# A change to a kernel

A Trainium2 kernel in raw Bass. Each change is traced through the code before it is run; then its result is given, and at the end why.

## The inputs

From the reference program:

~~~python
kernel_name = 'mk_adaln_ffn_d2_seqx_r8_21e392'
~~~

The reference program's inputs, by name, type and shape:

~~~text
x: float32 [128, 32, 512]
cond_128: float32 [128, 128]
fside_S_0: float32 [32]
L0_cond_weight: float32 [32, 8, 9]
L0_cond_c_weight: float32 [32, 128]
L0_ffn_W_base: float32 [512, 512]
L0_ffn_b_base: float32 [512]
L0_ffn_W_router: float32 [8, 512]
L0_ffn_A: float32 [8, 16, 512]
L0_ffn_B: float32 [8, 512, 16]
L1_cond_W0: float32 [128, 128]
L1_cond_b0: float32 [128]
L1_cond_W1: float32 [128, 128]
L1_cond_b1: float32 [128]
L1_cond_W2: float32 [128, 8]
L1_cond_b2: float32 [8]
L1_cond_weight: float32 [8, 32, 32, 1]
L1_cond_bias_k: float32 [8, 32]
L1_ffn_W_base: float32 [512, 512]
L1_ffn_b_base: float32 [512]
L1_ffn_W_router: float32 [8, 512]
L1_ffn_A: float32 [8, 16, 512]
L1_ffn_B: float32 [8, 512, 16]
~~~

## The kernel

This version passes the check below. Lines that stand in the diff are not repeated here, as marked.

~~~python
# ... lines 1 to 3 stand in the diff
F32 = mybir.dt.float32
F32R = mybir.dt.float32r
U32 = mybir.dt.uint32
ALU = mybir.AluOpType
ACT = mybir.ActivationFunctionType
AX = mybir.AxisListType
P = 128
N, C, D = 128, 32, 512
# ... lines 12 to 29 stand in the diff
        def sb(name, shape, dt=F32):
            return ctx.enter_context(nc.sbuf_tensor(name, shape, dt))
        def bank(name):
# ... lines 33 to 40 stand in the diff
        base_raw1 = sb("base_raw1", [P, KT, D])
        base_raws = [base_raw, base_raw1]
        base_w = [sb(f"base_w{y}", [P, 2, KT, D], F32R) for y in range(2)]
# ... lines 44 to 74 stand in the diff
        mix_part = [sb(f"mix_part{p}", [P, P], F32R) for p in range(2)]
        y1 = sb("y1", [P, D])
        yT = [[sb(f"yT{y}_{p}", [P, KT, P], F32R) for p in range(2)] for y in range(2)]
        res = sb("res", [P, D])
        ar_lo = [sb(f"ar_lo{y}", [P, AR]) for y in range(2)]
        ar = [sb(f"ar{y}", [P, AR]) for y in range(2)]
        top = [sb(f"top{y}", [P, 8]) for y in range(2)]
        top_i = [sb(f"top_i{y}", [P, 8], U32) for y in range(2)]
        top_f = [sb(f"top_f{y}", [P, 2]) for y in range(2)]
        ratio = [sb(f"ratio{y}", [P, 1]) for y in range(2)]
        denom = [sb(f"denom{y}", [P, 1]) for y in range(2)]
        wts = [sb(f"wts{y}", [P, 2]) for y in range(2)]
        gates = [sb(f"gates{y}", [P, 3, E]) for y in range(2)]
        hw = [sb(f"hw{y}", [P, ER]) for y in range(2)]
        hwT = [[sb(f"hwT{y}_{p}", [P, P], F32R) for p in range(2)] for y in range(2)]
        ps_conv, ps_t0, ps_mix, ps_t1 = bank("ps_conv"), bank("ps_t0"), bank("ps_mix"), bank("ps_t1")
        ps_out = [bank("ps_out0"), bank("ps_out1")]
        ps_ar = [bank("ps_ar0"), bank("ps_ar1")]
# ... lines 93 to 106 stand in the diff
        for n in ["ar", "arlo", "top", "ratio", "hw", "hwt", "hwh", "hwl", "yh", "yl", "b", "route"]:
            s[n] = [sem(f"s_{n}{y}") for y in range(2)]
        def need(eng, semaphore, value):
            if isinstance(value, int) and value <= 0:
                return
            eng.wait_ge(semaphore, value)
        def stages(eng, step):
            def at(t):
                step(t, lambda k: 0 <= t + k < TILES)
            for t in range(-1, 3):
                at(t)
            with eng.Fori(3, TILES - 2) as t:
# ... lines 119 to 144 stand in the diff
            sp.dma_start(bias[1][:, :], d["bias1"]).then_inc(l_bias[1], 16)
            def step(t, has):
                if has(0) and has(1):
                    load_tok(t + 1)
                if has(0) and has(2):
                    load_x(t + 2)
                if has(-2):
                    sp.wait_ge(s["out"], t - 1)
                    sp.dma_start(d["out"][t - 2], res[:, :]).then_inc(stored, 16)
            stages(sp, step)
            sp.wait_ge(stored, 16 * TILES)
        @block.tensor
        def _(pe):
            mm = nc.tensor.matmul
            def conv(t):
                if isinstance(t, int) and t == 0:
                    pe.wait_ge(conv_w_hi, 1)
# ... lines 162 to 186 stand in the diff
                       skip_group_check=True)
                pe.wait_ge(s["yl"][y], t + 1)
                for k in range(KT):
                    last = mm(ps_ar[y][:, 0:AR], yT[y][LO][:, k, :], ar_w[y][:, k, HI, :],
                              start=False, stop=(k == KT - 1), skip_group_check=True)
                last.then_inc(s["ar"][y], 1)
            def base_product(y, t, half):
                if half == 0:
                    if isinstance(t, int) and t == 0:
                        pe.wait_ge(w_hi[y], 2)
                        pe.wait_ge(w_lo[y], 2)
                    need(pe, s["x1"] if y == 0 else s["out"], t)
                for k in range(half * KT // 2, (half + 1) * KT // 2):
                    for n, (dp, wp) in enumerate(SPLITS):
                        mm(ps_out[y][:, :], yT[y][dp][:, k, :], base_w[y][:, wp, k, :],
# ... lines 202 to 208 stand in the diff
                    pe.wait_ge(w_lo[y], 3)
                pe.wait_ge(s["hwh"][y], t + 1)
                for n, (dp, wp) in enumerate(SPLITS):
                    if dp == LO:
                        pe.wait_ge(s["hwl"][y], t + 1)
                    last = mm(ps_out[y][:, :], hwT[y][dp][:, :], lb_w[y][:, wp, :],
                              start=False, stop=(n == len(SPLITS) - 1))
                last.then_inc(s["b"][y], 1)
            def mix_product(t):
                need(pe, s["y1"], t)
                for p, q in ((s["x1h"], s["mh"]), (s["x1l"], s["ml"])):
                    pe.wait_ge(p, t + 1)
                    pe.wait_ge(q, t + 1)
                for n, (dp, wp) in enumerate(SPLITS):
# ... lines 223 to 246 stand in the diff
                                  start=True, stop=True)
                    last.then_inc(mixk_mm, 1)
            def step(t, has):
                if has(0):
                    ar_product(0, t)
                if has(-2):
                    b_product(1, t - 2)
                if has(-1):
                    mix_product(t - 1)
# ... lines 256 to 262 stand in the diff
                if has(-1):
# ... lines 264 to 280 stand in the diff
            stages(pe, step)
        @block.scalar
# ... lines 283 to 304 stand in the diff
                act.wait_ge(l_base[y], 16)
# ... lines 306 to 319 stand in the diff
            def second_half(y, t):
                act.wait_ge(s["ar"][y], t + 1)
                need(act, s["hw"][y], t)
                copy(ar_lo[y][:, :], ps_ar[y][:, AR:2 * AR]).then_inc(s["arlo"][y], 1)
            def exp_ratio(y, t):
                act.wait_ge(s["top"][y], t + 1)
                nc.scalar.activation(ratio[y][:, :], top[y][:, 0:1], ACT.Exp, scale=-1.0,
                                     bias=top[y][:, 1:2]).then_inc(s["ratio"][y], 1)
            def turned_hw(y, t):
                act.wait_ge(s["hwt"][y], t + 1)
                need(act, s["b"][y], t)
                copy(hwT[y][HI][:, :], ps_ar[y][:, HWT]).then_inc(s["hwh"][y], 1)
            def step(t, has):
# ... lines 333 to 338 stand in the diff
                    nc.scalar.activation(y1[:, :], ps_mix[:, :], ACT.Identity,
                                         bias=mix_bias[:, bass.ds(t - 1, 1)]).then_inc(s["y1"], 1)
                    act.wait_ge(s["t1"], t)
                    need(act, s["b"][1], t - 1)
                    copy(yT[1][HI][:, :, :].rearrange("p a b -> p (a b)"), ps_t1[:, :]).then_inc(s["yh"][1], 1)
# ... lines 344 to 350 stand in the diff
                if has(-1):
                    second_half(1, t - 1)
                    exp_ratio(1, t - 1)
                if has(0):
                    act.wait_ge(s["x1"], t + 1)
                    need(act, s["mix"], t)
                    copy(x1_part[HI][:, :], x1[:, :]).then_inc(s["x1h"], 1)
                if has(2):
                    split_x(t + 2)
# ... lines 360 to 400 stand in the diff
                v.tensor_copy(att_mT[:, :], ps_t1[0:SPT * E, 0:N]).then_inc(mlp_dve, 1)
# ... lines 402 to 413 stand in the diff
                    dve.wait_ge(s["route"][y], t * LINKS + n)
                dve.wait_ge(s["arlo"][y], t + 1)
                link(v.tensor_tensor(ar[y][:, ER:AR], ps_ar[y][:, ER:AR], ar_lo[y][:, ER:AR], ALU.add))
# ... lines 417 to 422 stand in the diff
                link(v.max_index(top_i[y][:, :], top[y][:, :], ar[y][:, ER:AR]))
                done(3)
                link(v.reciprocal(wts[y][:, 0:1], denom[y][:, :]))
                done(4)
                link(v.tensor_copy(top_f[y][:, :], top_i[y][:, 0:2]))
# ... lines 428 to 438 stand in the diff
                v.tensor_tensor(hw[y][:, :].rearrange("p (e r) -> p e r", e=E),
                                ar[y][:, 0:ER].rearrange("p (e r) -> p e r", e=E),
                                gates[y][:, 2, :].unsqueeze(2).to_broadcast([P, E, R]),
                                ALU.mult).then_inc(s["hw"][y], 1)
# ... lines 443 to 456 stand in the diff
                        yT[1][HI][:, :, :].rearrange("p a b -> p (a b)").bitcast(F32)).then_inc(s["yl"][1], 1)
# ... lines 458 to 489 stand in the diff
                    low_weights(1)
            stages(dve, step)
        @block.gpsimd
        def _(pool):
# ... lines 494 to 500 stand in the diff
                    split_x(0)
                if has(-1):
                    if isinstance(t, int) and t == 1:
                        pool.wait_ge(l_bias[1], 16)
                    need(pool, s["out"], t - 1)
                    pool.wait_ge(s["x1"], t)
                    g.tensor_tensor(x1b[:, :], x1[:, :], bias[1][:, :], ALU.add).then_inc(s["x1b"], 1)
                if has(0):
                    if isinstance(t, int) and t == 0:
                        pool.wait_ge(l_bias[0], 16)
                    pool.wait_ge(tok_loaded, 16 * (t + 1))
                    need(pool, s["x1"], t)
                    g.tensor_tensor(xb[:, :], x_tok[:, :], bias[0][:, :], ALU.add).then_inc(s["xb"], 1)
                    pool.wait_ge(s["mh"], t + 1)
                    g.tensor_tensor(mix_part[LO][:, :],
                                    mix[:, bass.ds(t * SPT, SPT), :].rearrange("p a b -> p (a b)"),
                                    mix_part[HI][:, :].bitcast(F32), ALU.subtract).then_inc(s["ml"], 1)
                    pool.wait_ge(s["x1h"], t + 1)
                    g.tensor_tensor(x1_part[LO][:, :], x1[:, :], x1_part[HI][:, :].bitcast(F32),
                                    ALU.subtract).then_inc(s["x1l"], 1)
                if has(2):
                    split_x(t + 2)
            stages(pool, step)
def kernel(**inputs):
    import numpy as np
    import concourse.bacc as bacc
# ... lines 527 to 545 stand in the diff
    for j in range(SPT):
        kern[j, :, :, j, :] = wk
        bk[j, :, j, :] = i["L1_cond_bias_k"]
    def weights(layer, order):
        wb, a, r, b = (i[f"L{layer}_ffn_{n}"] for n in ("W_base", "A", "W_router", "B"))
        ar = np.concatenate([a.reshape(ER, D).T, r.T], axis=1)
        return {
            f"base{layer}": order(wb.T), f"ar{layer}": order(ar),
            f"lb{layer}": b.transpose(0, 2, 1).reshape(ER, D),
# ... lines 555 to 576 stand in the diff
    d = {k: nc.dram_tensor(f"in_{k}", a.shape, F32, kind="ExternalInput").ap() for k, a in arrays.items()}
    d["out"] = nc.dram_tensor("out", (TILES, P, D), F32, kind="ExternalOutput").ap()
    build(nc, d)
    r = run(nc, [{f"in_{k}": a for k, a in arrays.items()}], core_ids=[0])
    return r.results[0]["out"].reshape(N, C, D)
~~~

## The check

Each version is built for the chip and then run in the instruction-level simulator with its race detector on. The run must end, and the outputs must be finite and agree with the reference within bounds. A version can fail by a data race, a semaphore race, a deadlock, NaN or inf, wrong values, a read of memory that it has not written, or a refusal by the build. The simulator fills memory that was never written with NaN and refuses most reads of bytes that still belong to an earlier tile.

## Change 1, to the kernel above

~~~diff
--- before.py
+++ after.py
@@ -1,3 +1,4 @@
+import numpy as np
 import concourse.bass as bass
 from concourse import mybir
 from contextlib import ExitStack
@@ -12,18 +13,25 @@
 SPT = P // C
 TILES = N // SPT
 TAPS, GROUPS = 9, 4
-PH = 4
+PH = 8
 NB = D // PH
-NBP = NB + 2
-SHIFTS = 3
+NBP = NB + 1
+SHIFTS = 2
+HALVES = 2
+CH = C // HALVES
+HP = P // 2
 KT = D // P
 E, R = 8, 16
 ER = E * R
 AR = ER + E
 SCALING = 2.0
 HI, LO = 0, 1
+PAIRS = [0, 2, 1, 3]
+YH = [4, 1]
 SPLITS = [(HI, HI), (HI, LO), (LO, HI)]
 LINKS = 9
+PACK = {"condT": N, "cw": HALVES * P, "W0": P, "W1": P, "W2": E, "side": HALVES, "b0": 1, "b1": 1,
+        "b2": E, "ident": P, "iota": E, "own": SPT * E}
 def build(nc, d):
     ctx = ExitStack()
     with ctx:
@@ -33,8 +41,8 @@
             return ctx.enter_context(nc.psum_tensor(name, [P, 512], F32))
         def sem(name):
             return ctx.enter_context(nc.semaphore(name))
-        conv_raw = sb("conv_raw", [P, SHIFTS, P])
-        conv_w = sb("conv_w", [P, 2, SHIFTS, P], F32R)
+        conv_raw = sb("conv_raw", [P, HALVES, SHIFTS, P])
+        conv_w = sb("conv_w", [P, 2, HALVES, SHIFTS, P], F32R)
         base_raw = sb("base_raw", [P, KT, D])
         ar_raw = [sb(f"ar_raw{y}", [P, KT, AR]) for y in range(2)]
         lb_raw = [sb(f"lb_raw{y}", [P, D]) for y in range(2)]
@@ -44,31 +52,25 @@
         ar_w = [sb(f"ar_w{y}", [P, KT, 2, AR], F32R) for y in range(2)]
         lb_w = [sb(f"lb_w{y}", [P, 2, D], F32R) for y in range(2)]
         bias = [sb(f"bias{y}", [P, D]) for y in range(2)]
-        ident = sb("ident", [P, P])
-        iota = sb("iota", [P, E])
-        condT = sb("condT", [P, N])
-        cw_sb = sb("cw_sb", [P, P])
-        side_sb = sb("side_sb", [P, 1])
-        conv_bias = sb("conv_bias", [P, N])
-        w01 = sb("w01", [P, 2, P])
-        w2_sb = sb("w2_sb", [P, E])
-        b01 = sb("b01", [P, 2])
-        b2_sb = sb("b2_sb", [P, E])
+        pack = sb("pack", [P, sum(PACK.values())])
+        at = dict(zip(PACK, np.cumsum([0, *PACK.values()])))
+        condT, cw_sb, w0_sb, w1_sb, w2_sb, side_sb, b0_sb, b1_sb, b2_sb, ident, iota, own = (
+            pack[:, int(at[k]):int(at[k]) + n] for k, n in PACK.items())
+        conv_bias = sb("conv_bias", [P, HALVES, N])
         hid = sb("hid", [P, 2, N])
         att = sb("att", [P, 4, E])
         att_s = sb("att_s", [P, 4])
-        own = sb("own", [P, SPT, E])
         att_m = sb("att_m", [P, SPT, E])
         att_mT = sb("att_mT", [SPT * E, N])
         kern_sb = sb("kern_sb", [SPT * E, C, P])
         bk_sb = sb("bk_sb", [SPT * E, P])
         mix = sb("mix", [P, N, C])
         mix_bias = sb("mix_bias", [P, TILES])
-        x_raw = sb("x_raw", [P, SPT, NBP])
-        x_part = [sb(f"x_part{p}", [P, SPT, NBP], F32R) for p in range(2)]
+        x_raw = sb("x_raw", [P, HALVES, SPT, NBP])
+        x_part = [sb(f"x_part{p}", [P, HALVES, SPT, NBP], F32R) for p in range(2)]
         x_tok = sb("x_tok", [P, D])
         xb = sb("xb", [P, D])
-        y0 = sb("y0", [P, SPT, NB])
+        y0 = sb("y0", [P, HALVES, SPT, NB])
         x1 = sb("x1", [P, D])
         x1b = sb("x1b", [P, D])
         x1_part = [sb(f"x1_part{p}", [P, D], F32R) for p in range(2)]
@@ -93,14 +95,15 @@
         HWT = slice(2 * AR, 2 * AR + P)
         l_conv, l_base, l_ar, l_lb, l_bias = sem("l_conv"), [sem("l_base0"), sem("l_base1")], \
             [sem("l_ar0"), sem("l_ar1")], [sem("l_lb0"), sem("l_lb1")], [sem("l_bias0"), sem("l_bias1")]
-        l_const, l_cond, l_mlp, l_kern = sem("l_const"), sem("l_cond"), sem("l_mlp"), sem("l_kern")
+        l_pack, l_kern = sem("l_pack"), sem("l_kern")
         x_loaded, tok_loaded, stored = sem("x_loaded"), sem("tok_loaded"), sem("stored")
         conv_w_hi, conv_w_lo = sem("conv_w_hi"), sem("conv_w_lo")
         w_hi = [sem("w_hi0"), sem("w_hi1")]
         w_lo = [sem("w_lo0"), sem("w_lo1")]
         cb_mm, cb_ready = sem("cb_mm"), sem("cb_ready")
         mlp_mm, mlp_act, mlp_dve = sem("mlp_mm"), sem("mlp_act"), sem("mlp_dve")
-        mixk_mm, mixk_ready, mixb_ready = sem("mixk_mm"), sem("mixk_ready"), sem("mixb_ready")
+        mixk_mm, mixb_ready = sem("mixk_mm"), sem("mixb_ready")
+        mixk_ready = [sem("mixk_ready0"), sem("mixk_ready1")]
         names = ["xh", "xl", "xb", "conv", "y0", "t0", "x1", "x1h", "x1l", "x1b", "mh", "ml",
                  "mix", "y1", "t1", "out"]
         s = {n: sem("s_" + n) for n in names}
@@ -119,26 +122,34 @@
                 step(t, lambda k: True)
             for t in range(TILES - 2, TILES + 2):
                 at(t)
+        def quarter(part, hi, sample):
+            rows, tokens = slice(hi * HP, (hi + 1) * HP), slice(sample * HP, (sample + 1) * HP)
+            return (yT[0][part][rows, :, tokens].rearrange("p k (m o) -> p k m o", o=CH),
+                    ps_t0[tokens, :].rearrange("p (m l o) -> p l m o", m=SPT, l=PH)[:, hi * KT:(hi + 1) * KT])
+        def mixing_group(q):
+            return (mix[:, :, 4 * q:4 * q + 4],
+                    (ps_mix, ps_out[1])[q % 2][:, :].rearrange("p (c n) -> p n c", c=4))
         block = ctx.enter_context(nc.Block())
         @block.sync
         def _(sp):
             def load_x(t):
                 need(sp, s["xh"], t)
                 need(sp, s["xl"], t)
-                sp.dma_start(x_raw[:, :, :], d["x_phase"][t]).then_inc(x_loaded, 16)
+                sp.dma_start(x_raw[:, :, :, :], d["x_phase"][t]).then_inc(x_loaded, 16)
             def load_tok(t):
                 need(sp, s["xb"], t)
                 sp.dma_start(x_tok[:, :], d["x_tok"][t]).then_inc(tok_loaded, 16)
-            sp.dma_start(conv_raw[:, :, :], d["conv_w"]).then_inc(l_conv, 16)
+            sp.dma_start(pack[:, :], d["pack"]).then_inc(l_pack, 16)
+            sp.dma_start(conv_raw[:, :, :, :], d["conv_w"]).then_inc(l_conv, 16)
             load_x(0)
+            sp.dma_start(kern_sb[:, :, :], d["kern"]).then_inc(l_kern, 16)
+            sp.dma_start(bk_sb[:, :], d["bk"]).then_inc(l_kern, 16)
             sp.dma_start(ar_raw[0][:, :, :], d["ar0"]).then_inc(l_ar[0], 16)
             sp.dma_start(base_raws[0][:, :, :], d["base0"]).then_inc(l_base[0], 16)
             sp.dma_start(lb_raw[0][:, :], d["lb0"]).then_inc(l_lb[0], 16)
             sp.dma_start(bias[0][:, :], d["bias0"]).then_inc(l_bias[0], 16)
             load_tok(0)
             load_x(1)
-            sp.dma_start(kern_sb[:, :, :], d["kern"]).then_inc(l_kern, 16)
-            sp.dma_start(bk_sb[:, :], d["bk"]).then_inc(l_kern, 16)
             sp.dma_start(ar_raw[1][:, :, :], d["ar1"]).then_inc(l_ar[1], 16)
             sp.dma_start(base_raws[1][:, :, :], d["base1"]).then_inc(l_base[1], 16)
             sp.dma_start(lb_raw[1][:, :], d["lb1"]).then_inc(l_lb[1], 16)
@@ -162,25 +173,35 @@
                     pe.wait_ge(conv_w_lo, 1)
                 need(pe, s["y0"], t)
                 pe.wait_ge(s["xh"], t + 1)
-                pairs = [(shift, dp, wp) for dp, wp in SPLITS for shift in range(SHIFTS)]
-                for n, (shift, dp, wp) in enumerate(pairs):
-                    if n == 2 * SHIFTS:
-                        pe.wait_ge(s["xl"], t + 1)
-                    last = mm(ps_conv[:, :], conv_w[:, wp, shift, :], x_part[dp][:, :, shift:shift + NB],
-                              start=(n == 0), stop=(n == len(pairs) - 1))
+                for h in range(HALVES):
+                    for n, (dp, wp) in enumerate(SPLITS):
+                        if h == 0 and dp == LO:
+                            pe.wait_ge(s["xl"], t + 1)
+                        for shift in range(SHIFTS):
+                            last = mm(ps_conv[:, h * SPT * NB:(h + 1) * SPT * NB], conv_w[:, wp, h, shift, :],
+                                      x_part[dp][:, h, :, shift:shift + NB], start=(n == 0 and shift == 0),
+                                      stop=(n == len(SPLITS) - 1 and shift == SHIFTS - 1))
                 last.then_inc(s["conv"], 1)
-            def turn(y, src, dst, ready, free, done, t):
-                need(pe, free, t)
-                pe.wait_ge(ready, t + 1)
+            def turn0(t):
+                need(pe, s["yl"][0], t)
+                pe.wait_ge(s["y0"], t + 1)
+                for pair in range(SPT // 2):
+                    for h in range(HALVES):
+                        k = pair * HALVES + h
+                        last = nc.tensor.transpose(ps_t0[:, k * P:(k + 1) * P], y0[:, h, 2 * pair:2 * pair + 2, :], ident)
+                last.then_inc(s["t0"], 1)
+            def turn1(t):
+                need(pe, s["yl"][1], t)
+                pe.wait_ge(s["y1"], t + 1)
                 for k in range(KT):
-                    last = nc.tensor.transpose(dst[:, k * P:(k + 1) * P], src[:, k * P:(k + 1) * P], ident[:, :])
-                last.then_inc(done, 1)
+                    last = nc.tensor.transpose(ps_t1[:, k * P:(k + 1) * P], y1[:, k * P:(k + 1) * P], ident)
+                last.then_inc(s["t1"], 1)
             def ar_product(y, t):
                 if isinstance(t, int) and t == 0:
                     pe.wait_ge(w_hi[y], 1)
                     pe.wait_ge(w_lo[y], 1)
                 need(pe, s["hwl"][y], t)
-                pe.wait_ge(s["yh"][y], t + 1)
+                pe.wait_ge(s["yh"][y], (t + 1) * YH[y])
                 for k in range(KT):
                     mm(ps_ar[y][:, 0:2 * AR], yT[y][HI][:, k, :],
                        ar_w[y][:, k, :, :].rearrange("p a b -> p (a b)"), start=(k == 0), stop=False,
@@ -202,7 +223,7 @@
                            start=(k == 0 and n == 0), stop=False)
             def turn_hw(y, t):
                 pe.wait_ge(s["hw"][y], t + 1)
-                nc.tensor.transpose(ps_ar[y][:, HWT], hw[y][:, :], ident[:, :]).then_inc(s["hwt"][y], 1)
+                nc.tensor.transpose(ps_ar[y][:, HWT], hw[y][:, :], ident).then_inc(s["hwt"][y], 1)
             def b_product(y, t):
                 if isinstance(t, int) and t == 0:
                     pe.wait_ge(w_hi[y], 3)
@@ -223,24 +244,25 @@
                     last = mm(ps_mix[:, :], mix_part[wp][:, :], x1_part[dp][:, :],
                               start=(n == 0), stop=(n == len(SPLITS) - 1))
                 last.then_inc(s["mix"], 1)
-            pe.wait_ge(l_cond, 48)
-            mm(ps_mix[:, 0:N], cw_sb[:, :], condT[:, :], start=True, stop=True).then_inc(cb_mm, 1)
-            pe.wait_ge(l_mlp, 96)
-            mm(ps_t1[:, 0:N], w01[:, 0, :], condT[:, :], start=True, stop=True).then_inc(mlp_mm, 1)
+            pe.wait_ge(l_pack, 16)
+            for h in range(HALVES):
+                last = mm(ps_mix[:, h * N:(h + 1) * N], cw_sb[:, h * P:(h + 1) * P], condT, start=True, stop=True)
+            last.then_inc(cb_mm, 1)
+            mm(ps_t1[:, 0:N], w0_sb, condT, start=True, stop=True).then_inc(mlp_mm, 1)
             pe.wait_ge(mlp_act, 1)
-            mm(ps_t1[:, N:2 * N], w01[:, 1, :], hid[:, 0, :], start=True, stop=True).then_inc(mlp_mm, 1)
+            mm(ps_t1[:, N:2 * N], w1_sb, hid[:, 0, :], start=True, stop=True).then_inc(mlp_mm, 1)
             pe.wait_ge(mlp_act, 2)
-            mm(ps_t1[:, 2 * N:2 * N + E], hid[:, 1, :], w2_sb[:, :], start=True, stop=True).then_inc(mlp_mm, 1)
+            mm(ps_t1[:, 2 * N:2 * N + E], hid[:, 1, :], w2_sb, start=True, stop=True).then_inc(mlp_mm, 1)
             def mixing_setup():
                 pe.wait_ge(mlp_dve, 4)
                 nc.tensor.transpose(ps_t1[0:SPT * E, 0:N], att_m[:, :, :].rearrange("p a b -> p (a b)"),
-                                    ident[:, :]).then_inc(mlp_mm, 1)
+                                    ident).then_inc(mlp_mm, 1)
                 pe.wait_ge(mlp_dve, 5)
                 pe.wait_ge(l_kern, 32)
                 mm(ps_t1[:, N:2 * N], bk_sb[:, :], att_mT[:, :], start=True, stop=True).then_inc(mlp_mm, 1)
                 for q in range(C // 4):
                     if q >= 2:
-                        pe.wait_ge(mixk_ready, q - 1)
+                        pe.wait_ge(mixk_ready[q % 2], q // 2)
                     ps = (ps_mix, ps_out[1])[q % 2]
                     for c in range(4):
                         last = mm(ps[:, c * N:(c + 1) * N], kern_sb[:, 4 * q + c, :], att_mT[:, :],
@@ -256,7 +278,7 @@
                 if has(0):
                     base_product(0, t, 0)
                 if has(-1):
-                    turn(1, y1, ps_t1, s["y1"], s["yl"][1], s["t1"], t - 1)
+                    turn1(t - 1)
                 if has(0):
                     base_product(0, t, 1)
                     turn_hw(0, t)
@@ -264,17 +286,14 @@
                     ar_product(1, t - 1)
                 if has(0):
                     b_product(0, t)
-                if isinstance(t, int) and t == 0:
-                    mixing_setup()
                 if has(1):
                     conv(t + 1)
                 if has(-1):
                     base_product(1, t - 1, 0)
                 if has(1):
-                    if isinstance(t, int) and t == -1:
-                        pe.wait_ge(l_const, 48)
-                    turn(0, y0[:, :, :].rearrange("p a b -> p (a b)"), ps_t0, s["y0"], s["yl"][0],
-                         s["t0"], t + 1)
+                    turn0(t + 1)
+                if isinstance(t, int) and t == -1:
+                    mixing_setup()
                 if has(-1):
                     base_product(1, t - 1, 1)
                     turn_hw(1, t - 1)
@@ -283,22 +302,10 @@
         def _(act):
             def copy(dst, src):
                 return nc.scalar.activation(dst, src, ACT.Copy)
-            act.dma_start(condT[:, :], d["condT"]).then_inc(l_cond, 16)
-            act.dma_start(cw_sb[:, :], d["cw"]).then_inc(l_cond, 16)
-            act.dma_start(side_sb[:, :], d["side"]).then_inc(l_cond, 16)
-            act.dma_start(w01[:, 0, :], d["W0"]).then_inc(l_mlp, 16)
-            act.dma_start(w01[:, 1, :], d["W1"]).then_inc(l_mlp, 16)
-            act.dma_start(w2_sb[:, :], d["W2"]).then_inc(l_mlp, 16)
-            act.dma_start(b01[:, 0:1], d["b0"]).then_inc(l_mlp, 16)
-            act.dma_start(b01[:, 1:2], d["b1"]).then_inc(l_mlp, 16)
-            act.dma_start(b2_sb[:, :], d["b2"]).then_inc(l_mlp, 16)
-            act.dma_start(ident[:, :], d["ident"]).then_inc(l_const, 16)
-            act.dma_start(iota[:, :], d["iota"]).then_inc(l_const, 16)
-            act.dma_start(own[:, :, :], d["own"]).then_inc(l_const, 16)
             def split_x(t):
                 act.wait_ge(x_loaded, 16 * (t + 1))
                 need(act, s["conv"], t)
-                copy(x_part[HI][:, :, :], x_raw[:, :, :]).then_inc(s["xh"], 1)
+                copy(x_part[HI][:, :, :, :], x_raw[:, :, :, :]).then_inc(s["xh"], 1)
             def split_weights(y):
                 act.wait_ge(l_ar[y], 16)
                 copy(ar_w[y][:, :, HI, :], ar_raw[y][:, :, :]).then_inc(w_hi[y], 1)
@@ -306,14 +313,14 @@
                 copy(base_w[y][:, HI, :, :], base_raws[y][:, :, :]).then_inc(w_hi[y], 1)
                 act.wait_ge(l_lb[y], 16)
                 copy(lb_w[y][:, HI, :], lb_raw[y][:, :]).then_inc(w_hi[y], 1)
+            act.wait_ge(l_pack, 16)
+            act.wait_ge(mlp_mm, 1)
+            nc.scalar.activation(hid[:, 0, :], ps_t1[:, 0:N], ACT.Gelu, bias=b0_sb).then_inc(mlp_act, 1)
             act.wait_ge(l_conv, 16)
-            copy(conv_w[:, HI, :, :], conv_raw[:, :, :]).then_inc(conv_w_hi, 1)
+            copy(conv_w[:, HI, :, :, :], conv_raw[:, :, :, :]).then_inc(conv_w_hi, 1)
+            act.wait_ge(mlp_mm, 2)
+            nc.scalar.activation(hid[:, 1, :], ps_t1[:, N:2 * N], ACT.Gelu, bias=b1_sb).then_inc(mlp_act, 1)
             split_x(0)
-            for n in range(2):
-                act.wait_ge(mlp_mm, n + 1)
-                nc.scalar.activation(hid[:, n, :], ps_t1[:, n * N:(n + 1) * N], ACT.Gelu,
-                                     bias=b01[:, n:n + 1]).then_inc(mlp_act, 1)
-            split_weights(0)
             act.wait_ge(mlp_dve, 2)
             nc.scalar.activation(att[:, 1, :], att[:, 0, :], ACT.Exp, bias=att_s[:, 0:1],
                                  accum_out=att_s[:, 1:2]).then_inc(mlp_act, 1)
@@ -333,6 +340,8 @@
                 if has(0):
                     second_half(0, t)
                     exp_ratio(0, t)
+                    if isinstance(t, int) and t == 0:
+                        split_weights(1)
                 if has(-1):
                     act.wait_ge(s["mix"], t)
                     need(act, s["t1"], t - 1)
@@ -344,7 +353,8 @@
                 if has(0):
                     turned_hw(0, t)
                     if isinstance(t, int) and t == 0:
-                        act.wait_ge(mixk_ready, C // 4)
+                        act.wait_ge(mixk_ready[0], C // 8)
+                        act.wait_ge(mixk_ready[1], C // 8)
                     need(act, s["mix"], t)
                     copy(mix_part[HI][:, :], mix[:, bass.ds(t * SPT, SPT), :].rearrange("p a b -> p (a b)")
                          ).then_inc(s["mh"], 1)
@@ -360,41 +370,52 @@
                 if has(1):
                     act.wait_ge(s["t0"], t + 2)
                     need(act, s["b"][0], t + 1)
-                    copy(yT[0][HI][:, :, :].rearrange("p l (j o) -> p l j o", o=C),
-                         ps_t0[:, :].rearrange("p (j l o) -> p l j o", j=SPT, l=PH)).then_inc(s["yh"][0], 1)
+                    for sample in range(2):
+                        for hi in range(2):
+                            dst, src = quarter(HI, hi, sample)
+                            copy(dst, src).then_inc(s["yh"][0], 1)
+                if isinstance(t, int) and t == -1:
+                    split_weights(0)
+                    for q in range(1, C // 4, 2):
+                        act.wait_ge(mixk_mm, q + 1)
+                        copy(*mixing_group(q)).then_inc(mixk_ready[1], 1)
                 if has(-1):
                     turned_hw(1, t - 1)
-                if isinstance(t, int) and t == 0:
-                    split_weights(1)
             stages(act, step)
         @block.vector
         def _(dve):
             v = nc.vector
             def low(dst, src, hi):
                 return v.tensor_tensor(dst, src, hi, ALU.subtract)
-            def low_weights(y):
+            def low_weights(y, between=lambda n: None):
                 dve.wait_ge(w_hi[y], 1)
                 low(ar_w[y][:, :, LO, :], ar_raw[y][:, :, :], ar_w[y][:, :, HI, :].bitcast(F32)).then_inc(w_lo[y], 1)
+                between(0)
                 dve.wait_ge(w_hi[y], 2)
                 low(base_w[y][:, LO, :, :], base_raws[y][:, :, :],
                     base_w[y][:, HI, :, :].bitcast(F32)).then_inc(w_lo[y], 1)
+                between(1)
                 dve.wait_ge(w_hi[y], 3)
                 low(lb_w[y][:, LO, :], lb_raw[y][:, :], lb_w[y][:, HI, :].bitcast(F32)).then_inc(w_lo[y], 1)
             dve.wait_ge(conv_w_hi, 1)
-            low(conv_w[:, LO, :, :], conv_raw[:, :, :], conv_w[:, HI, :, :].bitcast(F32)).then_inc(conv_w_lo, 1)
+            low(conv_w[:, LO, :, :, :], conv_raw[:, :, :, :],
+                conv_w[:, HI, :, :, :].bitcast(F32)).then_inc(conv_w_lo, 1)
             dve.wait_ge(cb_mm, 1)
-            v.tensor_scalar(conv_bias[:, :], ps_mix[:, 0:N], side_sb[:, 0:1], None, ALU.add).then_inc(cb_ready, 1)
+            dve.wait_ge(l_pack, 16)
+            for h in range(HALVES):
+                v.tensor_scalar(conv_bias[:, h, :].rearrange("p (t q a) -> p t a q", q=2, a=2),
+                                ps_mix[:, h * N:(h + 1) * N].rearrange("p (t a q) -> p t a q", q=2, a=2),
+                                side_sb[:, h:h + 1], None, ALU.add).then_inc(cb_ready, 1)
             def softmax_setup():
                 dve.wait_ge(mlp_mm, 3)
-                v.tensor_tensor(att[:, 0, :], ps_t1[:, 2 * N:2 * N + E], b2_sb[:, :], ALU.add).then_inc(mlp_dve, 1)
+                v.tensor_tensor(att[:, 0, :], ps_t1[:, 2 * N:2 * N + E], b2_sb, ALU.add).then_inc(mlp_dve, 1)
                 dve.wait_ge(mlp_dve, 1)
                 v.tensor_reduce(att_s[:, 0:1], att[:, 0, :], AX.X, ALU.max, negate=True).then_inc(mlp_dve, 1)
                 dve.wait_ge(mlp_act, 3)
                 v.reciprocal(att_s[:, 2:3], att_s[:, 1:2]).then_inc(mlp_dve, 1)
                 dve.wait_ge(mlp_dve, 3)
-                dve.wait_ge(l_const, 48)
                 v.scalar_tensor_tensor(out=att_m[:, :, :], in0=att[:, 1:2, :].to_broadcast([P, SPT, E]),
-                                       scalar=att_s[:, 2:3], in1=own[:, :, :], op0=ALU.mult,
+                                       scalar=att_s[:, 2:3], in1=own.rearrange("p (j e) -> p j e", e=E), op0=ALU.mult,
                                        op1=ALU.mult).then_inc(mlp_dve, 1)
             def mixing_setup():
                 dve.wait_ge(mlp_mm, 4)
@@ -402,12 +423,10 @@
                 dve.wait_ge(mlp_mm, 5)
                 v.tensor_reduce(mix_bias[:, :], ps_t1[:, N:2 * N].rearrange("p (t j) -> p t j", j=SPT),
                                 AX.X, ALU.add).then_inc(mixb_ready, 1)
-                for q in range(C // 4):
-                    dve.wait_ge(mixk_mm, q + 1)
-                    ps = (ps_mix, ps_out[1])[q % 2]
-                    v.tensor_copy(mix[:, :, 4 * q:4 * q + 4],
-                                  ps[:, :].rearrange("p (c n) -> p n c", c=4)).then_inc(mixk_ready, 1)
-            def route(y, t):
+            def mixing_copy(q):
+                dve.wait_ge(mixk_mm, q + 1)
+                v.tensor_copy(*mixing_group(q)).then_inc(mixk_ready[0], 1)
+            def route(y, t, meanwhile, before_last):
                 def link(instruction):
                     instruction.then_inc(s["route"][y], 1)
                 def done(n):
@@ -417,6 +436,7 @@
                 done(1)
                 link(v.tensor_tensor(ar[y][:, 0:ER], ps_ar[y][:, 0:ER], ar_lo[y][:, 0:ER], ALU.add))
                 v.max(top[y][:, :], ar[y][:, ER:AR]).then_inc(s["top"][y], 1)
+                meanwhile()
                 dve.wait_ge(s["ratio"][y], t + 1)
                 link(v.tensor_scalar(denom[y][:, :], ratio[y][:, :], 1.0 / SCALING, 1.0 / SCALING,
                                      ALU.mult, ALU.add))
@@ -428,11 +448,12 @@
                 done(5)
                 link(v.tensor_tensor(wts[y][:, 1:2], ratio[y][:, :], wts[y][:, 0:1], ALU.mult))
                 done(6)
-                v.tensor_scalar(gates[y][:, 0, :], iota[:, :], top_f[y][:, 0:1], wts[y][:, 0:1],
+                v.tensor_scalar(gates[y][:, 0, :], iota, top_f[y][:, 0:1], wts[y][:, 0:1],
                                 ALU.is_equal, ALU.mult)
                 done(7)
-                link(v.tensor_scalar(gates[y][:, 1, :], iota[:, :], top_f[y][:, 1:2], wts[y][:, 1:2],
+                link(v.tensor_scalar(gates[y][:, 1, :], iota, top_f[y][:, 1:2], wts[y][:, 1:2],
                                      ALU.is_equal, ALU.mult))
+                before_last()
                 done(8)
                 link(v.tensor_tensor(gates[y][:, 2, :], gates[y][:, 0, :], gates[y][:, 1, :], ALU.add))
                 done(9)
@@ -443,14 +464,40 @@
             def turned_hw(y, t):
                 dve.wait_ge(s["hwh"][y], t + 1)
                 low(hwT[y][LO][:, :], ps_ar[y][:, HWT], hwT[y][HI][:, :].bitcast(F32)).then_inc(s["hwl"][y], 1)
+            def result(t):
+                dve.wait_ge(s["b"][1], t + 1)
+                dve.wait_ge(s["x1b"], t + 1)
+                need(dve, stored, t * 16)
+                v.tensor_tensor(res[:, :], ps_out[1][:, :], x1b[:, :], ALU.add).then_inc(s["out"], 1)
+            def middle(t):
+                dve.wait_ge(s["b"][0], t + 1)
+                dve.wait_ge(s["xb"], t + 1)
+                need(dve, s["x1h"], t)
+                need(dve, s["x1l"], t)
+                need(dve, s["x1b"], t)
+                v.tensor_tensor(x1[:, :], ps_out[0][:, :], xb[:, :], ALU.add).then_inc(s["x1"], 1)
+            def conv_out(t):
+                if isinstance(t, int) and t == 0:
+                    dve.wait_ge(cb_ready, HALVES)
+                dve.wait_ge(s["conv"], t + 1)
+                need(dve, s["t0"], t)
+                v.tensor_tensor(y0[:, :, :, :], ps_conv[:, :].rearrange("p (h j b) -> p h j b", h=HALVES, j=SPT),
+                                conv_bias[:, :, bass.ds(t * SPT, SPT)].unsqueeze(3)
+                                .to_broadcast([P, HALVES, SPT, NB]), ALU.add).then_inc(s["y0"], 1)
             def step(t, has):
-                if has(0):
-                    route(0, t)
-                if has(-2):
-                    dve.wait_ge(s["b"][1], t - 1)
-                    dve.wait_ge(s["x1b"], t - 1)
-                    need(dve, stored, (t - 2) * 16)
-                    v.tensor_tensor(res[:, :], ps_out[1][:, :], x1b[:, :], ALU.add).then_inc(s["out"], 1)
+                def meanwhile0():
+                    if has(-2):
+                        result(t - 2)
+                def meanwhile1():
+                    if has(0):
+                        middle(t)
+                def before_last1():
+                    if has(1):
+                        conv_out(t + 1)
+                if has(0):
+                    route(0, t, meanwhile0, lambda: None)
+                else:
+                    meanwhile0()
                 if has(-1):
                     dve.wait_ge(s["yh"][1], t)
                     low(yT[1][LO][:, :, :].rearrange("p a b -> p (a b)"), ps_t1[:, :],
@@ -458,32 +505,24 @@
                 if has(0):
                     turned_hw(0, t)
                 if has(-1):
-                    route(1, t - 1)
-                if has(0):
-                    dve.wait_ge(s["b"][0], t + 1)
-                    dve.wait_ge(s["xb"], t + 1)
-                    need(dve, s["x1h"], t)
-                    need(dve, s["x1l"], t)
-                    need(dve, s["x1b"], t)
-                    v.tensor_tensor(x1[:, :], ps_out[0][:, :], xb[:, :], ALU.add).then_inc(s["x1"], 1)
-                if isinstance(t, int) and t == 0:
+                    route(1, t - 1, meanwhile1, before_last1)
+                else:
+                    meanwhile1()
+                    before_last1()
+                if isinstance(t, int) and t == -1:
+                    softmax_setup()
                     mixing_setup()
                 if has(1):
-                    if isinstance(t, int) and t == -1:
-                        dve.wait_ge(cb_ready, 1)
-                    dve.wait_ge(s["conv"], t + 2)
-                    need(dve, s["t0"], t + 1)
-                    v.tensor_tensor(y0[:, :, :], ps_conv[:, :].rearrange("p (j b) -> p j b", j=SPT),
-                                    conv_bias[:, bass.ds((t + 1) * SPT, SPT)].unsqueeze(2).to_broadcast([P, SPT, NB]),
-                                    ALU.add).then_inc(s["y0"], 1)
-                    if isinstance(t, int) and t == -1:
-                        low_weights(0)
-                        softmax_setup()
-                    dve.wait_ge(s["yh"][0], t + 2)
-                    low(yT[0][LO][:, :, :].rearrange("p l (j o) -> p l j o", o=C),
-                        ps_t0[:, :].rearrange("p (j l o) -> p l j o", j=SPT, l=PH),
-                        yT[0][HI][:, :, :].rearrange("p l (j o) -> p l j o", o=C).bitcast(F32)
-                        ).then_inc(s["yl"][0], 1)
+                    for sample in range(2):
+                        dve.wait_ge(s["yh"][0], (t + 1) * YH[0] + 2 * sample + 2)
+                        for hi in range(2):
+                            dst, src = quarter(LO, hi, sample)
+                            last = low(dst, src, quarter(HI, hi, sample)[0].bitcast(F32))
+                    last.then_inc(s["yl"][0], 1)
+                if isinstance(t, int) and t == -1:
+                    mixing_copy(0)
+                    low_weights(0, lambda n: mixing_copy(2 * n + 2))
+                    mixing_copy(6)
                 if has(-1):
                     turned_hw(1, t - 1)
                 if isinstance(t, int) and t == 0:
@@ -494,7 +533,7 @@
             g = nc.gpsimd
             def split_x(t):
                 pool.wait_ge(s["xh"], t + 1)
-                g.tensor_tensor(x_part[LO][:, :, :], x_raw[:, :, :], x_part[HI][:, :, :].bitcast(F32),
+                g.tensor_tensor(x_part[LO][:, :, :, :], x_raw[:, :, :, :], x_part[HI][:, :, :, :].bitcast(F32),
                                 ALU.subtract).then_inc(s["xl"], 1)
             def step(t, has):
                 if isinstance(t, int) and t == -1:
@@ -527,19 +566,21 @@
     from concourse.bass_utils import run_bass_kernel_spmd as run
     i = {k: np.asarray(v) for k, v in inputs.items()}
     x = i["x"]
-    xp = np.zeros((TILES, C, PH, SPT, NBP), x.dtype)
-    xp[..., 1:NB + 1] = x.reshape(TILES, SPT, C, NB, PH).transpose(0, 2, 4, 1, 3)
+    lead = TAPS // 2
+    xp = np.zeros((TILES, SPT, HALVES, CH, NBP, PH), x.dtype)
+    xp.reshape(TILES, SPT, HALVES, CH, NBP * PH)[..., lead:lead + D] = x.reshape(TILES, SPT, HALVES, CH, D)
+    xp = xp.transpose(0, 3, 5, 2, 1, 4)[..., PAIRS, :]
     w = i["L0_cond_weight"]
-    cw = np.zeros((C, PH, SHIFTS, PH, C), w.dtype)
+    cw = np.zeros((CH, PH, HALVES, SHIFTS, PH, CH), w.dtype)
     cg = C // GROUPS
     for sh in range(SHIFTS):
         for pi in range(PH):
             for po in range(PH):
-                k = PH * (sh - 1) + pi - po + TAPS // 2
+                k = PH * sh + pi - po
                 if 0 <= k < TAPS:
-                    for q in range(GROUPS):
-                        at = slice(q * cg, (q + 1) * cg)
-                        cw[at, pi, sh, po, at] = w[at, :, k].T
+                    for g in range(GROUPS):
+                        h, q = divmod(g * cg, CH)
+                        cw[q:q + cg, pi, h, sh, po, q:q + cg] = w[g * cg:(g + 1) * cg, :, k].T
     wk = i["L1_cond_weight"][..., 0]
     kern = np.zeros((SPT, E, C, SPT, C), wk.dtype)
     bk = np.zeros((SPT, E, SPT, C), wk.dtype)
@@ -555,22 +596,27 @@
             f"bias{layer}": np.tile(i[f"L{layer}_ffn_b_base"], (P, 1)),
         }
     f = np.float32
-    arrays = {
-        "x_phase": xp.reshape(TILES, P, SPT, NBP),
-        "x_tok": x.reshape(TILES, P, D),
-        "conv_w": cw.reshape(P, SHIFTS, P),
-        **weights(0, lambda a: a.reshape(P, KT, -1)),
-        **weights(1, lambda a: a.reshape(KT, P, -1).transpose(1, 0, 2)),
+    halves = lambda a: np.concatenate([np.tile(a[..., h * CH:(h + 1) * CH], PH) for h in range(HALVES)], -1)
+    pack = {
         "condT": i["cond_128"].T,
-        "cw": np.tile(i["L0_cond_c_weight"].T, (1, PH)),
-        "side": np.tile(i["fside_S_0"], PH)[:, None],
+        "cw": halves(i["L0_cond_c_weight"].T),
         "W0": i["L1_cond_W0"], "W1": i["L1_cond_W1"], "W2": i["L1_cond_W2"],
+        "side": halves(i["fside_S_0"]).reshape(HALVES, P).T,
         "b0": i["L1_cond_b0"][:, None], "b1": i["L1_cond_b1"][:, None],
         "b2": np.tile(i["L1_cond_b2"], (P, 1)),
-        "kern": kern.reshape(SPT * E, C, P), "bk": bk.reshape(SPT * E, P),
         "ident": np.eye(P, dtype=f),
         "iota": np.tile(np.arange(E, dtype=f), (P, 1)),
-        "own": np.repeat(np.tile(np.eye(SPT, dtype=f), (P // SPT, 1)), E, axis=1).reshape(P, SPT, E),
+        "own": np.repeat(np.tile(np.eye(SPT, dtype=f), (P // SPT, 1)), E, axis=1),
+    }
+    assert {k: a.shape[1] for k, a in pack.items()} == PACK
+    arrays = {
+        "x_phase": xp.reshape(TILES, P, HALVES, SPT, NBP),
+        "x_tok": x.reshape(TILES, P, D),
+        "conv_w": cw.reshape(P, HALVES, SHIFTS, P),
+        **weights(0, lambda a: a.reshape(NB, 2, KT, -1).transpose(1, 0, 2, 3).reshape(P, KT, -1)),
+        **weights(1, lambda a: a.reshape(KT, P, -1).transpose(1, 0, 2)),
+        "pack": np.concatenate(list(pack.values()), axis=1),
+        "kern": kern.reshape(SPT * E, C, P), "bk": bk.reshape(SPT * E, P),
     }
     arrays = {k: np.ascontiguousarray(a) for k, a in arrays.items()}
     nc = bacc.Bacc("TRN2", target_bir_lowering=False, num_devices=1)
~~~

### Trace

1. Hunks in order.
- Constants: PH 8, NB 64, NBP 65, SHIFTS 2, HALVES 2, CH 16, HP 64, `PAIRS`, `YH`, `PACK`.
- Buffers: `conv_raw`, `conv_w`, `x_raw`, `x_part`, `y0` and `conv_bias` gain a halves axis. Twelve constant tiles become views of `pack`.
- Semaphores: `l_pack` replaces `l_const`, `l_cond`, `l_mlp`; `mixk_ready` becomes a pair.
- Helpers `quarter` and `mixing_group`; SP load order; `conv`; `turn` becomes `turn0`/`turn1`; `ar_product` waits `(t+1)*YH[y]`.
- PE prologue; `mixing_setup` moves to t = -1.
- ACT: loads removed, prologue reordered, `split_weights(1)` earlier, four quarter copies, odd mixing copies.
- DVE: `low_weights` callbacks, route callbacks, `result`/`middle`/`conv_out`, setup at t = -1.
- Pool: 4-D `split_x`. Host: new layouts and `pack`.

2. Pack. The widths are 128+256+128+128+8+2+1+1+8+128+8+32 = 828. The unpacked names follow the order of `PACK`, and `cumsum` starts at 0. The host dictionary has the same keys and widths, so its assert holds. PE, ACT and DVE each execute `wait_ge(l_pack, 16)` before any view is read, and one DMA feeds that semaphore. SBUF growth is about 2.5 KiB in a total near 150 KiB.

3. Convolution values. `xp` puts x at padded index 4..515 of 520 = 65*8. Its partition is c*8+pi after the transpose, as in `cw`. Output d = 8b+po and tap k need padded index 8b+po+k = 8(b+sh)+pi, so k = 8*sh+pi-po, which is the coded line. The maximum, po+k = 15, fits two shifts. Groups of 8 channels: `divmod(g*8, 16)` gives the half and offset, and a half never needs the other. In PSUM, half 0 fills columns 0:256 and half 1 columns 256:512. The second `start=True` clears the bank's bits, but half 0 has already finished its six matmuls, so no sum is lost.

4. Sample order. Position 2*pair+s must hold sample 2s+pair. `PAIRS` = [0,2,1,3] does so. In `conv_bias` the destination position q*2+a takes source sample a*2+q, the same permutation. After `turn0`, `ps_t0[s*64+b, pair*256+h*128+po*16+o]` holds the value. `quarter` sends it to row hi*64+b, slab po-4*hi, token s*64+(2*pair+h)*16+o = (2s+pair)*32+channel, which is the natural order. Layer 0 weights, reshaped (64,2,4,-1) and transposed, place feature 8b+4hi+k at row hi*64+b, slab k. These agree, and `bias0`, `x_tok` and the layer 1 mix stay natural.

5. Operand legality. `quarter` has three free dims [4,4,16], as the old split had three. Source partitions 64..127 go to destination 0..63 in one case. In the DVE subtract one input is PSUM and only one is SBUF, so the two-SBUF-input quadrant hazard does not arise. `conv_out` reads [2,4,64] with a stride-0 last dim: three free dims. `turn0` passes a [P,2,64] slice of `y0` to `transpose`, contiguous 128 elements, where the old code flattened first. Would the builder refuse a 3-D input beside a 2-D output? The matmul already takes a 3-D moving operand with a 2-D output; for `transpose` the printed lines do not decide. It stays as residual risk.

6. Is ACT against DVE in `ps_t0` a bank conflict? DVE starts sample 0 at `yh[0]` >= 4(t+1)+2 while ACT copies sample 1. DVE reads partitions 0..63 and ACT reads 64..127. The Trainium skill's PSUM page states that different quadrants of one bank may be accessed together. For sample 1 DVE waits for the count of 4. All increments of `yh[0]` come from in-order ACT, so a count of 2 means the first two copies. Bytes in `yT[0][HI]` are disjoint by token as well. PE refills `ps_t0` only after `yl[0]`, which follows all four `yh`.

7. Prologue by hand. PE: cb into `ps_mix`, W0; ACT Gelu gives `mlp_act` 1; W1; Gelu gives 2; W2 gives `mlp_mm` 3. ACT then does `split_x(0)` and waits `mlp_dve` 2. DVE: `conv_w_lo`, `conv_bias` twice (`cb_ready` 2), `conv_out(0)` waits 2 and `conv` 1. PE `conv(0)` needs `xh`, `xl` 1, both independent of softmax. DVE softmax reaches `mlp_dve` 2, ACT Exp gives `mlp_act` 3, DVE reaches 4. PE, past `turn0(0)`, transposes, DVE copies to 5, PE runs `bk`. ACT's `split_x(1)` needs `x_loaded` 32, which SP issues after `xh`/`xl` 1. No cycle.

8. Mixing groups. q=2 needs `mixk_ready[0]` 1, from `mixing_copy(0)`. q=3 needs `[1]` 1, from ACT after `split_weights(0)`. DVE's copy 2 sits after `w_hi` 1 and copy 4 after `w_hi` 2; ACT raises both before its own copies and depends on no DVE signal there. q=4..7 need 2,2,3,3, each supplied. Totals are 4 and 4 = C//8. Even groups use `ps_mix` with DVE, odd ones `ps_out[1]` with ACT. PE overwrites `ps_mix` at q=0: the cb read is covered, since DVE waited `cb_ready` 2 before `y0` and PE waited `y0`.

9. Does anything order `mix_bias` and later bank reuse? `mixb_ready` is not waited on in the printed ACT lines. ACT waits `mixk_ready[0]` 4 at t = 0, raised by DVE after the reduce on its in-order queue; `y1` comes at t = 1. `mix_product(0)` waits `mh` 1 and `base_product(1,0,0)` follows it on PE; ACT gave `mh` only after both waits.

10. Steady step t, DVE callbacks. `result(t-2)` sits after `top[0]`; `b[1]` >= t-1 comes from PE right after `ar_product(0,t)`, whose `hwl[1]` was made at step t-1. `x1b` >= t-1 is from Pool step t-1. `middle(t)` sits after `top[1]`; PE reaches `b_product(0,t)` after `ar_product(1,t-1)`, and its `hwh/hwl[0]` precede `route(1)`. `xb` t+1 needs `out` t-1, already given. ACT finishes `exp_ratio(1)` from `top[1]` alone, then waits `x1` t+1. `conv_out(t+1)` needs PE `conv(t+1)`, which follows `b_product(0,t)`, with `xl` t+2 from Pool step t-1. `turn0(t+1)` follows, then `turn_hw(1)` after `hw[1]`. No loop closes.

11. Route counts: callbacks do not call `link`, so LINKS stays 9 and `done(8)` still follows link 8. Ends: t=31 skips `conv_out`; t=32 runs `result(30)` through the else branch and `route(1,31)`; t=33 runs `result(31)`. `stored` is reached.

12. `split_weights(1)` at t = 0 needs `ar1`, `base1`, `lb1`, which SP queues before its stages and after `load_x(1)`. DVE's `low_weights(1)` ends step 0, and PE needs it at step 1. This ordering is sound.

13. Weighing: no fault was found. The riskiest new access is ACT and DVE sharing `ps_t0`, closed by the `2 * sample + 2` wait and the 64-partition split. The unflattened `transpose` input is the remaining doubt. The version should pass.

Verdict before the run: it passes the check (chance of passing: 84 in 100).

### Result

The version passed the check.

## Why change 1 passed

A near version failed with a data race:

~~~text
PsumBankConflict: PSUM bank conflict (core 0): DVE READ(ps_t0) and the earlier Activation READ(ps_t0) both use PSUM bank 1, partitions 0-31, and nothing orders them: the earlier instruction is Activation instruction #9 and engine DVE is only synchronized with Activation instructions through #7.
Prior Instruction I-806 : ACT Activation out=[dt.float32r@yT0_0_set+32768:[[512, 64], [128, 4], [1, 64]]] in=[dt.float32@ps_t0_set+64:[[512, 64], [16, 4], [128, 4], [1, 16]], 0, 1, 0] func=ActivationFunctionType.Copy  update:S[s_yh0]++1
[cut]
~~~

From that version to this one:

~~~diff
--- before.py
+++ after.py
@@ -371,6 +371,6 @@
                     act.wait_ge(s["t0"], t + 2)
                     need(act, s["b"][0], t + 1)
-                    for hi in range(2):
-                        for sample in range(2):
+                    for sample in range(2):
+                        for hi in range(2):
                             dst, src = quarter(HI, hi, sample)
                             copy(dst, src).then_inc(s["yh"][0], 1)
@@ -514,8 +514,9 @@
                     mixing_setup()
                 if has(1):
-                    for n, (hi, sample) in enumerate([(0, 0), (0, 1), (1, 0), (1, 1)]):
-                        dve.wait_ge(s["yh"][0], (t + 1) * YH[0] + n + 1)
-                        dst, src = quarter(LO, hi, sample)
-                        last = low(dst, src, quarter(HI, hi, sample)[0].bitcast(F32))
+                    for sample in range(2):
+                        dve.wait_ge(s["yh"][0], (t + 1) * YH[0] + 2 * sample + 2)
+                        for hi in range(2):
+                            dst, src = quarter(LO, hi, sample)
+                            last = low(dst, src, quarter(HI, hi, sample)[0].bitcast(F32))
                     last.then_inc(s["yl"][0], 1)
                 if isinstance(t, int) and t == -1:
~~~

The easiest place to break is `ps_t0`, one PSUM bank that ACT copies and DVE subtracts in quarters. The row set read depends on `sample` alone: `tokens = slice(sample * HP, (sample + 1) * HP)`, so `hi` only selects columns.

Here both engines put `sample` outermost, and DVE waits for `(t + 1) * YH[0] + 2 * sample + 2`. At t = -1 it starts sample 0 at count 2. Both ACT reads of partitions 0-63 are then done, and only 64-127 remain. It starts sample 1 at count 4, after every ACT read.

The near version ran `hi` outermost and let DVE start after each single copy (`+ n + 1`). The message's ACT instruction #9 reads `ps_t0_set+64` and writes `yT0_0_set+32768`. Offset 64 is 4*16 columns and 32768 is 64 rows of 512, so this is the hi = 1, sample 0 copy. DVE was synchronized only through #7, two copies earlier, which is likely its first subtract, on partitions 0-31 of the same bank.

The deciding rule is in the message and in the Trainium skill's PSUM page: accesses by two engines to one bank and quadrant must be ordered, even when both read. The page reports such reads as errors with wrong data on trn2, and different quadrants of a bank as clean.

The trace in hindsight. The forecast was right. Step 6 decided it, naming the shared bank, the row split and the `2 * sample + 2` wait. The near version's message confirms that this order carries the result.

Step 2 is false in "a total near 150 KiB": the printed tiles add up to about 160 KiB per partition, still below the roughly 208 KiB usable. Its growth of about 2.5 KiB recounts correctly (2564 bytes), and so do the 828 columns. Step 1 is also off in "Twelve constant tiles become views": ten tiles become twelve views, because `w01` and `b01` each held two of them.

The pass settles step 5's doubt about the `transpose` input that is not flattened. Step 9 spoke only of the printed ACT lines for `mixb_ready`, but its ordering rests on printed waits.

To carry over. When two engines drain one PSUM bank in pieces, list the partitions of each piece in issue order, and check that the reader's semaphore count covers every earlier-engine access to its 32-partition quadrants, reads included, not only the piece whose result it needs.
